# A change to a kernel

A Trainium2 kernel in Tile for eight cores. Each change is traced through the code before it is run; then its result is given, and at the end why.

## The inputs

From the reference program:

~~~python
kernel_name = 'mk_macaron_d1_jaxref_r8_247ae2'
~~~

The reference program's inputs, by name, type and shape, before any split over the cores:

~~~text
L0_attn_x: bfloat16 [32, 256, 128]
L0_attn_Wq: bfloat16 [128, 128]
L0_attn_bq: bfloat16 [128]
L0_attn_Wk: bfloat16 [128, 128]
L0_attn_Wv: bfloat16 [128, 128]
L0_attn_bv: bfloat16 [128]
L0_attn_Wo: bfloat16 [128, 128]
L0_attn_bo: bfloat16 [128]
L0_ffn_shared_gate: bfloat16 [256, 128]
L0_ffn_shared_up: bfloat16 [256, 128]
L0_ffn_shared_down: bfloat16 [128, 256]
L0_ffn_gate_w: bfloat16 [8, 128, 256]
L0_ffn_up_w: bfloat16 [8, 128, 256]
L0_ffn_down_w: bfloat16 [8, 256, 128]
L0_ffn_router_w: bfloat16 [8, 128]
L0_ffn_routing_bias: bfloat16 [8]
~~~

## The kernel

This version passes the check below.

~~~python
import numpy as np
from contextlib import ExitStack
import concourse.bass as bass
import concourse.tile as tile
from concourse import mybir
from concourse.masks import make_identity
F32 = mybir.dt.float32
BF = mybir.dt.bfloat16
U32 = mybir.dt.uint32
AF = mybir.ActivationFunctionType
OP = mybir.AluOpType
PSUM = bass.MemoryType.PSUM
DRAM = bass.MemoryType.DRAM
P = 128
E = 8
NB = 4
TB = 256
SC = 8.0 ** -0.25
def input_shard_spec():
    return {"L0_attn_x": (("core_a", "core_b", "hbm"), None, None)}
def kernel(tc, ins, outs):
    nc = tc.nc
    out = outs[0]
    x = ins["L0_attn_x"]
    with ExitStack() as ctx:
        cst = ctx.enter_context(tc.tile_pool(name="cst", bufs=1))
        wk = ctx.enter_context(tc.tile_pool(name="wk", bufs=2))
        hp = ctx.enter_context(tc.tile_pool(name="hp", bufs=4))
        psA = ctx.enter_context(tc.tile_pool(name="psA", bufs=1, space=PSUM))
        psG = ctx.enter_context(tc.tile_pool(name="psG", bufs=2, space=PSUM))
        psM = ctx.enter_context(tc.tile_pool(name="psM", bufs=2, space=PSUM))
        drp = ctx.enter_context(tc.tile_pool(name="drp", bufs=4, space=DRAM))
        ident = cst.tile([P, P], BF, name="ident")
        make_identity(nc, ident[:])
        mhalf = cst.tile([P, 8], F32, name="mhalf")
        nc.gpsimd.memset(mhalf[:], -0.5)
        wrm = cst.tile([P, 1], F32, name="wrm")
        nc.scalar.activation(wrm[:], mhalf[:, 0:1], AF.Silu)
        onesf = cst.tile([P, P], BF, name="onesf")
        nc.gpsimd.memset(onesf[:], 1.0)
        zer = cst.tile([P, P], BF, name="zer")
        nc.gpsimd.memset(zer[:], 0.0)
        iot = cst.tile([P, E], F32, name="iot")
        for e in range(E):
            nc.gpsimd.memset(iot[:, e:e + 1], float(e))
        xb = cst.tile([P, NB, 2, P], BF, name="xb")
        def load_x(b0, n):
            nc.sync.dma_start(
                out=xb[:, b0:b0 + n, :, :].rearrange("p b j h -> p b (j h)"),
                in_=x[b0:b0 + n, :, :].rearrange("b (p j) h -> p b (j h)", j=2))
        load_x(0, 1)
        rw = cst.tile([E, P], BF, name="rw")
        nc.scalar.dma_start(out=rw[:], in_=ins["L0_ffn_router_w"][:, :])
        sgu = cst.tile([P, 4, P], BF, name="sgu")
        nc.scalar.dma_start(out=sgu[:, 0:2, :], in_=ins["L0_ffn_shared_gate"][:, :].rearrange("(c p) h -> p c h", p=P))
        nc.sync.dma_start(out=sgu[:, 2:4, :], in_=ins["L0_ffn_shared_up"][:, :].rearrange("(c p) h -> p c h", p=P))
        biasb = cst.tile([P, E], BF, name="biasb")
        nc.scalar.dma_start(out=biasb[:], in_=ins["L0_ffn_routing_bias"][:].partition_broadcast(P))
        gw = cst.tile([P, E, 256], BF, name="gw")
        uw = cst.tile([P, E, 256], BF, name="uw")
        dw = cst.tile([P, E, 2, P], BF, name="dw")
        sdn = cst.tile([P, 256], BF, name="sdn")
        def load_w(t, name, c):
            es = slice(4 * c, 4 * c + 4)
            if t is dw:
                nc.sync.dma_start(out=t[:, es, :, :], in_=ins[name][es, :, :].rearrange("e (c i) h -> i e c h", i=P))
            else:
                nc.sync.dma_start(out=t[:, es, :], in_=ins[name][es, :, :].rearrange("e h i -> h e i"))
        load_w(gw, "L0_ffn_gate_w", 0)
        load_x(1, 1)
        load_w(gw, "L0_ffn_gate_w", 1)
        nc.sync.dma_start(out=sdn[:], in_=ins["L0_ffn_shared_down"][:, :])
        load_w(uw, "L0_ffn_up_w", 0)
        load_w(dw, "L0_ffn_down_w", 0)
        load_w(uw, "L0_ffn_up_w", 1)
        load_x(2, 2)
        load_w(dw, "L0_ffn_down_w", 1)
        wqn = cst.tile([P, 4, P], BF, name="wqn")
        for i, n in enumerate(("Wq", "Wk", "Wv", "Wo")):
            nc.sync.dma_start(out=wqn[:, i, :], in_=ins["L0_attn_" + n][:, :])
        bq = cst.tile([P, 1], BF, name="bq")
        nc.sync.dma_start(out=bq[:], in_=ins["L0_attn_bq"][:].rearrange("(d o) -> d o", o=1))
        rows = cst.tile([P, 2 * P + E], BF, name="rows")
        nc.gpsimd.memset(rows[:], 0.0)
        sel0 = cst.tile([P, P], BF, name="sel0")
        nc.gpsimd.memset(sel0[:], 0.0)
        nc.gpsimd.memset(sel0[0:1, :], 1.0)
        nc.sync.dma_start(out=rows[0:1, 0:P], in_=ins["L0_attn_bv"][:].unsqueeze(0))
        nc.sync.dma_start(out=rows[0:1, P:2 * P], in_=ins["L0_attn_bo"][:].unsqueeze(0))
        nc.sync.dma_start(out=rows[0:1, 2 * P:], in_=ins["L0_ffn_routing_bias"][:].unsqueeze(0))
        maskd = nc.inline_tensor(np.kron(np.eye(16), np.ones((8, 8))).astype(np.float32), name="bdmask")
        mask = cst.tile([P, P], F32, name="mask")
        nc.sync.dma_start(out=mask[:], in_=maskd[:, :])
        evs = [cst.tile([P, 8, TB], BF, name=f"ev{b}") for b in range(NB)]
        ET = mybir.EngineType
        cc = ctx.enter_context(tc.collective(replica_groups=[list(range(8))], shared_outs=[t[:] for t in evs], sems=NB))
        ctx.enter_context(tc.manual_schedule(engines={ET.PE, ET.Activation, ET.DVE, ET.Pool}))
        rhl = cst.tile([P, 3, E], BF, name="rhl")
        rT = rhl[:, 2, :]
        sg = cst.tile([P, 256], BF, name="sg")
        su = cst.tile([P, 256], BF, name="su")
        sd = cst.tile([P, 2, P], BF, name="sd")
        tkq = cst.tile([P, 4, P], BF, name="tkq")
        wts = {"Wq": tkq[:, 0, :], "kv": tkq[:, 1:3, :].rearrange("p c h -> p (c h)"), "Wo": tkq[:, 3, :]}
        bqs = cst.tile([P, 1], F32, name="bqs")
        wt8 = cst.tile([E, TB], BF, name="wt8")
        accs = [psA.tile([P, 2, 2, P], F32, name=f"acc{k}", tag=f"acc{k}") for k in range(2)]
        opened = [False, False]
        def A(b):
            return accs[b // 2][:, b % 2, :, :]
        def acc_mm(b, o, lhsT, rhs, stop=False):
            nc.tensor.matmul(o, lhsT=lhsT, rhs=rhs, start=not opened[b // 2], stop=stop, skip_group_check=True)
            opened[b // 2] = True
        class Buf:
            def __init__(self, pool=None, shape=None, dt=None, tag=None, bufs=1, obj=None):
                self.pool, self.shape, self.dt, self.tag, self.bufs, self.obj = pool, shape, dt, tag, bufs, obj
                self.uses = []
            def __getitem__(self, k):
                return self.obj[k]
        class Task:
            pass
        tasks = []
        def task(eng, dur, prio, fn, R=(), W=(), A_=(), extra=0.0, fixed=None):
            t = Task()
            t.eng, t.dur, t.prio, t.fn, t.extra, t.fixed = eng, dur, prio, fn, extra, fixed
            t.deps, t.allocs, t.fin, t.idx = set(), [], None, len(tasks)
            for kind, bs in (("R", R), ("W", W), ("A", A_)):
                for bf in bs:
                    for k2, t2 in bf.uses:
                        if (kind == "R" and k2 != "R") or kind == "W" or (kind == "A" and k2 != "A"):
                            t.deps.add(t2)
                    if bf.obj is None and not bf.uses:
                        t.allocs.append(bf)
                    bf.uses.append((kind, t))
            t.deps.discard(t)
            tasks.append(t)
            return t
        LAT = {("ACT", "DVE"): .142, ("ACT", "PE"): .163, ("DVE", "ACT"): .128, ("DVE", "DVE"): .127,
               ("DVE", "PE"): .149, ("DVE", "POOL"): .155, ("PE", "ACT"): .197, ("PE", "DVE"): .196,
               ("POOL", "DVE"): .07, ("POOL", "PE"): .098, ("POOL", "ACT"): .08, ("POOL", "POOL"): .104,
               ("PE", "PE"): 0.0}
        def lat(e1, e2):
            return LAT.get((e1, e2), .15)
        def run_schedule():
            free = {}
            rings = {}
            waiting = {t: len(t.deps) for t in tasks}
            succ = {t: [] for t in tasks}
            for t in tasks:
                for d in t.deps:
                    succ[d].append(t)
            cand = {}
            def release(t):
                t.ready = max([0.0] + [d.fin + d.extra + lat(d.eng, t.eng) for d in t.deps])
                cand.setdefault(t.eng, []).append(t)
            for t in tasks:
                if not waiting[t]:
                    release(t)
            left = len(tasks)
            while left:
                best = None
                for e, lst in cand.items():
                    f = free.get(e, 0.0)
                    eb = None
                    for t in lst:
                        r = t.ready
                        ok = True
                        for bf in t.allocs:
                            ring = rings.get(bf.tag, ())
                            if len(ring) >= bf.bufs:
                                for _, u in ring[-bf.bufs].uses:
                                    if u.fin is None:
                                        ok = False
                                        break
                                    r = max(r, u.fin + lat(u.eng, e))
                            if not ok:
                                break
                        if not ok:
                            continue
                        st = max(r, f)
                        key = (st, t.prio, t.idx)
                        if eb is None or key < eb[0]:
                            eb = (key, t)
                    if eb is not None and (best is None or eb[0] < best[0]):
                        best = eb
                assert best is not None, "schedule deadlock"
                (st, _, _), t = best
                cand[t.eng].remove(t)
                for bf in t.allocs:
                    rings.setdefault(bf.tag, []).append(bf)
                    bf.obj = bf.pool.tile(bf.shape, bf.dt, name=bf.tag, tag=bf.tag, bufs=bf.bufs)
                t.st = st
                t.fin = t.fixed if t.fixed is not None else st + t.dur * (1.6 if t.eng == "PE" and st < 5.1 else 1.0)
                if t.fixed is None:
                    free[t.eng] = t.fin
                t.fn()
                left -= 1
                for u in succ[t]:
                    waiting[u] -= 1
                    if not waiting[u]:
                        release(u)
        def loaded(obj, at):
            bf = Buf(obj=obj)
            task(f"L{len(tasks)}", 0, 0, lambda: None, W=[bf], fixed=at)
            return bf
        def persist(obj):
            return Buf(obj=obj)
        def wkb(tag, shape, dt=F32, bufs=3):
            return Buf(wk, shape, dt, tag, bufs)
        def psb(tag, shape, dt):
            return Buf(psM if tag == "m" else psG, shape, dt, tag, 2)
        bx = [loaded(xb, t) for t in (2.0, 4.3, 8.8, 8.8)]
        brw = loaded(rw, 2.4)
        bsgu = loaded(sgu, 4.1)
        bbias = loaded(biasb, 4.4)
        bgw = [loaded(gw, 3.8), loaded(gw, 5.3)]
        bsd0 = loaded(sdn, 5.5)
        buw = [loaded(uw, 6.2), loaded(uw, 8.4)]
        bdw = [loaded(dw, 7.6), loaded(dw, 10.2)]
        bwqn = loaded(wqn, 11.0)
        bmsc = loaded(rows, 12.8)
        bready = loaded(onesf, 1.5)
        brhl, bsg, bsu, bsd, btkq, bbqs, bwt8 = (persist(o) for o in (rhl, sg, su, sd, tkq, bqs, wt8))
        bA = [persist(accs[b // 2]) for b in range(NB)]
        xTs, xrs, ws, xuses = {}, {}, {}, {}
        def transT(prio, src, bsrc, tag, bufs, pstag="m"):
            ps = psb(pstag, [P, TB], BF)
            xT = wkb(tag, [P, TB], BF, bufs)
            def f():
                for j in range(2):
                    nc.tensor.transpose(ps[:, j * P:(j + 1) * P], src(j), ident[:])
            task("PE", .14, prio, f, R=[bsrc], W=[ps])
            task("ACT", .264, prio, lambda: nc.scalar.copy(xT[:], ps[:]), R=[ps], W=[xT])
            return xT
        def stats(pr, src, bsrc):
            mv = wkb("mv", [P, 2, 2], bufs=4)
            st = [wkb("st", [P, 6], bufs=8) for _ in range(2)]
            ve = wkb("ve", [P, 2], bufs=4)
            rs = wkb("rs", [P, 2], bufs=6)
            for j in range(2):
                task("DVE", .2, pr(), lambda j=j: nc.vector.bn_stats(st[j][:], src(j)), R=[bsrc], W=[st[j]])
            for j in range(2):
                task("DVE", .075, pr(), lambda j=j: nc.vector.bn_aggr(mv[:, j, :], st[j][:]), R=[st[j]], A_=[mv])
            task("DVE", .07, pr(), lambda: nc.vector.tensor_scalar(ve[:], mv[:, :, 1], 1e-5, None, OP.add), R=[mv], W=[ve])
            task("POOL", .664, pr(), lambda: nc.gpsimd.tensor_tensor(rs[:], ve[:], mhalf[:, :2], OP.pow), R=[ve], W=[rs])
            return mv, rs
        def layernorm(pr, b, tag, bufs):
            src = lambda j: A(b)[:, j, :]
            mv, rs = stats(pr, src, bA[b])
            nm = wkb("nm", [P, 2], bufs=4)
            task("DVE", .071, pr(), lambda: nc.vector.scalar_tensor_tensor(nm[:], mv[:, :, 0], -1.0, rs[:], OP.mult, OP.mult),
                 R=[mv, rs], W=[nm])
            xn = wkb("xn", [P, 2, P], BF)
            for j in range(2):
                task("ACT", .344, pr(), lambda j=j: nc.scalar.activation(
                    xn[:, j, :], src(j), AF.Identity, bias=nm[:, j:j + 1], scale=rs[:, j:j + 1]), R=[bA[b], nm, rs], A_=[xn])
            return transT(pr(), lambda j: xn[:, j, :], xn, tag, bufs), rs
        def route(pr, lg, tag):
            sh = [P, 2, E]
            def T(n, s, dt=F32):
                return wkb(n + tag, s, dt)
            sl, rl, p, mx, ix = T("sl", sh), T("rl", sh), T("p", sh), T("mx", [P, 2, 8]), T("ix", [P, 2, 8], U32)
            s, r, wn, o0, o1, w = T("s_", [P, 2]), T("r_", [P, 2]), T("wn", [P, 2, 2]), T("o0", sh), T("o1", sh), T("w", [P, E, 2], BF)
            o = [o0, o1]
            task("ACT", .107, pr(), lambda: nc.scalar.activation(sl[:], lg[:], AF.Silu), R=[lg], W=[sl])
            task("DVE", .169, pr(), lambda: nc.vector.reciprocal(rl[:], lg[:]), R=[lg], W=[rl])
            task("DVE", .085, pr(), lambda: nc.vector.tensor_tensor(p[:], sl[:], rl[:], OP.mult), R=[sl, rl], W=[p])
            for j in range(2):
                task("DVE", .077, pr(), lambda j=j: nc.vector.max(mx[:, j, :], p[:, j, :]), R=[p], A_=[mx])
            for j in range(2):
                task("DVE", .077, pr(), lambda j=j: nc.vector.max_index(ix[:, j, :], mx[:, j, :], p[:, j, :]), R=[p, mx], A_=[ix])
            task("DVE", .071, pr(), lambda: nc.vector.tensor_tensor(s[:], mx[:, :, 0], mx[:, :, 1], OP.add), R=[mx], W=[s])
            for k in range(2):
                task("DVE", .085, pr(), lambda k=k: nc.vector.tensor_tensor(
                    o[k][:], iot[:].unsqueeze(1).broadcast_to(sh), ix[:, :, k:k + 1].broadcast_to(sh), OP.is_equal),
                    R=[ix], W=[o[k]])
            task("DVE", .081, pr(), lambda: nc.vector.reciprocal(r[:], s[:]), R=[s], W=[r])
            task("DVE", .073, pr(), lambda: nc.vector.scalar_tensor_tensor(
                wn[:], mx[:, :, 0:2], 0.5, r[:].unsqueeze(2).broadcast_to([P, 2, 2]), OP.mult, OP.mult), R=[mx, r], W=[wn])
            en, ev = ("POOL", nc.gpsimd) if tag != "p0" else ("DVE", nc.vector)
            for k in range(2):
                task(en, .17 if en == "POOL" else .085, pr(), lambda k=k: ev.tensor_tensor(
                    o[k][:], o[k][:], wn[:, :, k:k + 1].broadcast_to(sh), OP.mult), R=[wn], W=[o[k]])
            task(en, .174 if en == "POOL" else .085, pr(), lambda: ev.tensor_tensor(w[:].rearrange("p e j -> p j e"), o0[:], o1[:], OP.add),
                 R=[o0, o1], W=[w])
            return w
        def bcast(pr, w):
            ps = psb("m", [P, TB], BF)
            wt = wkb("wt", [2 * E, P], BF)
            wb = wkb("wb", [P, E, TB], BF, 4)
            task("PE", .07, pr(), lambda: nc.tensor.transpose(ps[:2 * E, :P], w[:].rearrange("p e j -> p (e j)"), ident[:]),
                 R=[w], W=[ps])
            task("ACT", .158, pr(), lambda: nc.scalar.copy(wt[:], ps[:2 * E, :P]), R=[ps], W=[wt])
            def f():
                wd = drp.tile([2 * E, P], BF, name="wd", tag="wd")
                nc.sync.dma_start(out=wd[:, :], in_=wt[:])
                for c in range(2):
                    nc.sync.dma_start(out=wb[:, 4 * c:4 * c + 4, :],
                                      in_=wd[8 * c:8 * c + 8, :].rearrange("a b -> (a b)").partition_broadcast(P))
            task("SP", 3.0, pr(), f, R=[wt], W=[wb], extra=2.3)
            return wb
        def logits1(pr, xr, rs, tag):
            lgp = psb("m", [P, 2, E], F32)
            def f():
                for k in range(2):
                    for q in range(2):
                        nc.tensor.matmul(lgp[:, k, :], lhsT=xr[:, k * P:(k + 1) * P], rhs=rhl[:, q, :],
                                         start=(q == 0), stop=(q == 1))
            task("PE", .15, pr(), f, R=[xr, brhl], W=[lgp])
            l0 = wkb("l0" + tag, [P, 2, E])
            l1 = wkb("l1" + tag, [P, 2, E])
            for k in range(2):
                task("DVE", .138, pr(), lambda k=k: nc.vector.scalar_tensor_tensor(
                    l0[:, k, :], lgp[:, k, :], rs[:, k:k + 1], biasb[:], OP.mult, OP.add), R=[lgp, rs, bbias], A_=[l0])
            task("DVE", .077, pr(), lambda: nc.vector.tensor_scalar(l1[:], l0[:], 1e-12, None, OP.add), R=[l0], W=[l1])
            return l1
        def ramp(a0, step):
            c = [a0 - step]
            def pr():
                c[0] += step
                return c[0]
            return pr
        def fill():
            acc_mm(3, A(3), zer[:], onesf[:].unsqueeze(1).broadcast_to([P, 2, P]))
        def init_acc(b):
            def f():
                for j in range(2):
                    acc_mm(b, A(b)[:, j, :], ident[:], xb[:, b, j, :])
            return f
        for _ in range(44):
            task("PE", .131, 1000, fill, R=[bready], A_=[bA[3]])
        pr = ramp(-50.0, 0.01)
        mv0, rs0 = stats(pr, lambda j: xb[:, 0, j, :], bx[0])
        rst, rmv = wkb("rst", [E, 6], bufs=1), wkb("rmv", [E, 2], bufs=1)
        rhi, rlo = wkb("rhi", [E, P], BF, 1), wkb("rlo", [E, P], BF, 1)
        task("DVE", .2, -48, lambda: nc.vector.bn_stats(rst[:], rw[:]), R=[brw], W=[rst])
        task("DVE", .075, -48, lambda: nc.vector.bn_aggr(rmv[:], rst[:]), R=[rst], W=[rmv])
        xr0 = transT(-49, lambda j: xb[:, 0, j, :], bx[0], "xr", 4, "u")
        xn0 = wkb("xn", [P, 2, P], BF)
        for j in range(2):
            task("DVE", .223, -49, lambda j=j: nc.vector.tensor_scalar(
                xn0[:, j, :], xb[:, 0, j, :], mv0[:, j, 0:1], rs0[:, j:j + 1], OP.subtract, OP.mult),
                R=[bx[0], mv0, rs0], A_=[xn0])
        task("DVE", .163, -48, lambda: nc.vector.tensor_scalar(rhi[:], rw[:], rmv[:, 0:1], None, OP.subtract), R=[brw, rmv], W=[rhi])
        task("DVE", .263, -48, lambda: nc.vector.scalar_tensor_tensor(rlo[:], rw[:], rmv[:, 0:1], rhi[:], OP.subtract, OP.subtract),
             R=[brw, rmv, rhi], W=[rlo])
        task("PE", .14, -20, init_acc(0), R=[bx[0]], A_=[bA[0]])
        sgp = psb("g", [P, 4, P], BF)
        def f():
            for i in range(4):
                nc.tensor.transpose(sgp[:, i, :], sgu[:, i, :], ident[:])
        task("PE", .28, -45, f, R=[bsgu], W=[sgp])
        task("ACT", .264, -45, lambda: nc.scalar.copy(sg[:], sgp[:, 0:2, :].rearrange("p c h -> p (c h)")), R=[sgp], W=[bsg])
        task("ACT", .264, -44, lambda: nc.scalar.copy(su[:], sgp[:, 2:4, :].rearrange("p c h -> p (c h)")), R=[sgp], W=[bsu])
        xTs[(0, 0)] = transT(-49, lambda j: xn0[:, j, :], xn0, "xTf1", 4)
        rps = psb("u", [P, 3, E], BF)
        def f():
            for i, t in enumerate((rhi, rlo, None)):
                nc.tensor.transpose(rps[:, i, :], t[:] if t is not None else rw[:], ident[:E, :E])
        task("PE", .2, -47, f, R=[rhi, rlo, brw], W=[rps])
        task("DVE", .08, -47, lambda: nc.vector.tensor_copy(rhl[:], rps[:]), R=[rps], W=[brhl])
        pr = ramp(-40.0, 0.01)
        w0 = route(pr, logits1(pr, xr0, rs0, "p0"), "p0")
        wt8p = psb("m", [E, 2, P], BF)
        def f():
            for j in range(2):
                nc.tensor.transpose(wt8p[:, j, :], w0[:, :, j], ident[:])
        task("PE", .14, -30, f, R=[w0], W=[wt8p])
        task("DVE", .198, -30, lambda: nc.vector.tensor_copy(wt8[:], wt8p[:].rearrange("e j t -> e (j t)")), R=[wt8p], W=[bwt8])
        ws[(0, 0)] = None
        sdp = psb("m", [P, 2, P], BF)
        def f():
            for c in range(2):
                nc.tensor.transpose(sdp[:, c, :], sdn[:, c * P:(c + 1) * P], ident[:])
        task("PE", .14, -2, f, R=[bsd0], W=[sdp])
        task("ACT", .264, -2, lambda: nc.scalar.mul(sd[:], sdp[:], 0.5), R=[sdp], W=[bsd])
        def pro(b, pr):
            task("PE", .14, pr(), init_acc(b), R=[bx[b]], A_=[bA[b]])
            xT, rs = layernorm(pr, b, "xTf1", 4)
            xTs[(0, b)] = xT
            xr = transT(pr(), lambda j: xb[:, b, j, :], bx[b], "xr", 4)
            ws[(0, b)] = bcast(pr, route(pr, logits1(pr, xr, rs, "p1"), "m"))
        pro(1, ramp(-3.0, 0.15))
        pro(2, ramp(2.0, 0.25))
        pro(3, ramp(9.0, 0.3))
        awp = psb("m", [P, 4, P], BF)
        def f():
            for i in range(4):
                nc.tensor.transpose(awp[:, i, :], wqn[:, i, :], ident[:])
        task("PE", .28, 7, f, R=[bwqn], W=[awp])
        task("ACT", .478, 7, lambda: nc.scalar.copy(tkq[:], awp[:]), R=[awp], W=[btkq])
        task("DVE", .07, 7, lambda: nc.vector.tensor_scalar(bqs[:], bq[:], SC, None, OP.mult), R=[bwqn], W=[bbqs])
        def mid(b, pr):
            xT, _ = layernorm(pr, b, "xTm", 3)
            qp, kp = psb("m", [P, TB], F32), psb("m", [P, 2, 256], F32)
            pq0, pq = wkb("pq0", [P, TB], BF), wkb("pq", [P, TB], BF)
            k0, k1, v1 = wkb("k0", [P, 2, P], BF), wkb("k1", [P, 2, P], BF), wkb("v1", [P, 2, P], BF)
            task("PE", .131, pr(), lambda: nc.tensor.matmul(qp[:], lhsT=wts["Wq"], rhs=xT[:], start=True, stop=True),
                 R=[xT, btkq], W=[qp])
            task("ACT", .358, pr(), lambda: nc.scalar.activation(pq0[:], qp[:], AF.Silu, bias=bqs[:], scale=SC), R=[qp, bbqs], W=[pq0])
            def f():
                for j in range(2):
                    nc.tensor.matmul(kp[:, j, :], lhsT=xT[:, j * P:(j + 1) * P], rhs=wts["kv"],
                                     start=(j == 0), stop=False, skip_group_check=True)
                nc.tensor.matmul(kp[:, :, P:256], lhsT=sel0[:], rhs=rows[:, 0:P].unsqueeze(1).broadcast_to([P, 2, P]),
                                 start=False, stop=True, skip_group_check=True)
            task("PE", .4, pr(), f, R=[xT, btkq, bmsc], W=[kp])
            task("ACT", .264, pr(), lambda: nc.scalar.activation(k0[:], kp[:, :, 0:P], AF.Silu, scale=SC), R=[kp], W=[k0])
            task("ACT", .264, pr(), lambda: nc.scalar.copy(v1[:], kp[:, :, P:256]), R=[kp], W=[v1])
            task("DVE", .135, pr(), lambda: nc.vector.tensor_scalar(pq[:], pq0[:], 1.0, None, OP.add), R=[pq0], W=[pq])
            task("DVE", .135, pr(), lambda: nc.vector.tensor_scalar(k1[:], k0[:], 1.0, None, OP.add), R=[k0], W=[k1])
            pkv, mp = psb("m", [P, P], F32), psb("m", [P, P], F32)
            kvm, ms = wkb("kvm", [P, P], BF), wkb("ms", [P, P], BF)
            def f():
                for j in range(2):
                    nc.tensor.matmul(pkv[:], lhsT=v1[:, j, :], rhs=k1[:, j, :], start=(j == 0), stop=(j == 1))
            task("PE", .14, pr(), f, R=[v1, k1], W=[pkv])
            task("DVE", .202, pr(), lambda: nc.vector.tensor_tensor(kvm[:], pkv[:], mask[:], OP.mult), R=[pkv, bmsc], W=[kvm])
            task("PE", .07, pr(), lambda: nc.tensor.matmul(mp[:], lhsT=kvm[:], rhs=wts["Wo"], start=True, stop=True),
                 R=[kvm, btkq], W=[mp])
            task("ACT", .158, pr(), lambda: nc.scalar.copy(ms[:], mp[:]), R=[mp], W=[ms])
            def f():
                acc_mm(b, A(b), sel0[:], rows[:, P:2 * P].unsqueeze(1).broadcast_to([P, 2, P]))
                for j in range(2):
                    acc_mm(b, A(b)[:, j, :], pq[:, j * P:(j + 1) * P], ms[:])
            task("PE", .27, pr(), f, R=[pq, ms, bmsc], A_=[bA[b]])
            xT2, _ = layernorm(pr, b, "xTf2", 4)
            xTs[(1, b)] = xT2
            lgp = psb("m", [P, 2, E], F32)
            lg = wkb("lgm", [P, 2, E])
            def f():
                for j in range(2):
                    nc.tensor.matmul(lgp[:, j, :], lhsT=xT2[:, j * P:(j + 1) * P], rhs=rT, start=(j == 0), stop=False,
                                     skip_group_check=True)
                nc.tensor.matmul(lgp[:], lhsT=sel0[:], rhs=rows[:, 2 * P:].unsqueeze(1).broadcast_to([P, 2, E]),
                                 start=False, stop=True, skip_group_check=True)
            task("PE", .15, pr(), f, R=[xT2, brhl, bmsc], W=[lgp])
            task("DVE", .08, pr(), lambda: nc.vector.tensor_scalar(lg[:], lgp[:], 1e-12, None, OP.add), R=[lgp], W=[lg])
            ws[(1, b)] = bcast(pr, route(pr, lg, "m"))
        def fin(b):
            ob = persist(cst.tile([P, TB], BF, name=f"ob{b}"))
            task("ACT", .264, 200, lambda: nc.scalar.copy(ob[:].rearrange("p (j h) -> p j h", j=2), A(b)), R=[bA[b]], W=[ob])
            ev = persist(evs[b])
            def f():
                inc = cc.remote_dma_broadcast_einops(evs[b][:], ob[:], remote_sem=cc.sems[b], repeat="R p f -> S p R f")
                cc.wait_inc(cc.sems[b], inc, acquire=[evs[b][:]])
            task("POOL", .1, 200, f, R=[ob], W=[ev], extra=2.6)
            task("SP", .5, 200, lambda: nc.sync.dma_start(
                out=out[:, :, :].rearrange("(r b) (p j) h -> b p r (j h)", b=4, j=2)[b], in_=evs[b][:]), R=[ev])
        def unit(n, f_, b, e):
            xT = xTs[(f_, b)]
            g = psb("g", [P, 2, TB], F32)
            u = psb("u", [P, 2, TB], F32)
            s = Buf(hp, [P, 2, TB], BF, "s", 10)
            h = Buf(hp, [P, 2, TB], BF, "h", 4)
            if e < 0:
                bg, bu, bd = [bsg], [bsu], [bsd]
            else:
                c = e // 4
                bg, bu, bd = [bgw[c]], [buw[c]], [bdw[c]]
                k = e // 2
                if (f_, b, k) not in xuses:
                    xu = Buf(hp, [P, 2, TB], BF, "xu", 6)
                    xuses[(f_, b, k)] = xu
                    xi = lambda: xT[:].unsqueeze(1).broadcast_to([P, 2, TB])
                    wb = ws[(f_, b)]
                    if wb is None:
                        bc = psb("m", [P, 2, TB], F32)
                        def fb():
                            for i in range(2):
                                nc.tensor.matmul(bc[:, i, :], lhsT=ident[0:E, 2 * k + i:2 * k + i + 1].broadcast_to([E, P]),
                                                 rhs=wt8[:], start=True, stop=True)
                        task("PE", .262, n - 5, fb, R=[bwt8], W=[bc])
                        if k < 2:
                            task("DVE", .602, n - 5, lambda: nc.vector.tensor_tensor(xu[:], xi(), bc[:], OP.mult), R=[bc, xT], W=[xu])
                        else:
                            wbe = wkb("wbe", [P, 2, TB], BF, 2)
                            task("ACT", .478, n - 5, lambda: nc.scalar.copy(wbe[:], bc[:]), R=[bc], W=[wbe])
                            task("POOL", 1.107, n - 5, lambda: nc.gpsimd.tensor_tensor(xu[:], xi(), wbe[:], OP.mult), R=[wbe, xT], W=[xu])
                    else:
                        task("POOL", 1.107, n - 3, lambda: nc.gpsimd.tensor_tensor(xu[:], xi(), wb[:, 2 * k:2 * k + 2, :], OP.mult),
                             R=[wb, xT], W=[xu])
                xu = xuses[(f_, b, k)]
            def fg():
                gl = sg[:] if e < 0 else gw[:, e, :]
                for c in range(2):
                    nc.tensor.matmul(g[:, c, :], lhsT=gl[:, c * P:(c + 1) * P], rhs=xT[:], start=True, stop=True)
            t = task("PE", .262, n - 2, fg, R=[xT] + bg, W=[g])
            order(t, "g")
            task("ACT", .478, n - 2, lambda: nc.scalar.activation(s[:], g[:], AF.Silu), R=[g], W=[s])
            def fu():
                ul = su[:] if e < 0 else uw[:, e, :]
                r = xT[:] if e < 0 else xu[:, e % 2, :]
                for c in range(2):
                    nc.tensor.matmul(u[:, c, :], lhsT=ul[:, c * P:(c + 1) * P], rhs=r, start=True, stop=True)
            t = task("PE", .262, n, fu, R=([xT] if e < 0 else [xu]) + bu, W=[u])
            order(t, "u")
            task("DVE", .602, n, lambda: nc.vector.tensor_tensor(h[:], s[:], u[:], OP.mult), R=[s, u], W=[h])
            def fd():
                for c in range(2):
                    dl = sd[:, c, :] if e < 0 else dw[:, e, c, :]
                    for j in range(2):
                        acc_mm(b, A(b)[:, j, :], h[:, c, j * P:(j + 1) * P], dl, stop=(f_ == 1 and e == E - 1 and c == 1))
            task("PE", .264, n - 1, fd, R=[h] + bd, A_=[bA[b]])
        prev = {}
        def order(t, k):
            if k in prev:
                t.deps.add(prev[k])
            prev[k] = t
        n = 0
        for f_ in range(2):
            for b in range(NB):
                for e in range(-1, E):
                    unit(n, f_, b, e)
                    n += 1
                if f_ == 0:
                    mid(b, ramp(n, 0.35))
                else:
                    fin(b)
        run_schedule()
        import sys, collections
        bs = collections.defaultdict(collections.Counter)
        for t in tasks:
            if t.fixed is None:
                bs[t.eng][int(t.st // 5)] += t.dur
        for e in bs:
            print("PRED", e, round(sum(bs[e].values()),1), [int(bs[e][k] * 20) for k in range(20)], file=sys.stderr)
        print("PRED END", max(t.fin for t in tasks), file=sys.stderr)
~~~

## The check

Each version is built for the chip and then run in the instruction-level simulator with its race detector on. The run must end, and the outputs must be finite and agree with the reference within bounds. A version can fail by a data race, a semaphore race, a deadlock, NaN or inf, wrong values, a read of memory that it has not written, or a refusal by the build. The simulator fills memory that was never written with NaN and refuses most reads of bytes that still belong to an earlier tile. Tile gives a tile its slot at its first write; tiles of one tag take their slots in the order in which the code first writes them, while other ready work may be reordered; a deadlock over slots is found when the kernel is built.

## Change 1, to the kernel above

~~~diff
--- before.py
+++ after.py
@@ -189,7 +189,6 @@
                 for bf in t.allocs:
                     rings.setdefault(bf.tag, []).append(bf)
                     bf.obj = bf.pool.tile(bf.shape, bf.dt, name=bf.tag, tag=bf.tag, bufs=bf.bufs)
-                t.st = st
                 t.fin = t.fixed if t.fixed is not None else st + t.dur * (1.6 if t.eng == "PE" and st < 5.1 else 1.0)
                 if t.fixed is None:
                     free[t.eng] = t.fin
@@ -242,7 +241,7 @@
             for j in range(2):
                 task("DVE", .075, pr(), lambda j=j: nc.vector.bn_aggr(mv[:, j, :], st[j][:]), R=[st[j]], A_=[mv])
             task("DVE", .07, pr(), lambda: nc.vector.tensor_scalar(ve[:], mv[:, :, 1], 1e-5, None, OP.add), R=[mv], W=[ve])
-            task("POOL", .664, pr(), lambda: nc.gpsimd.tensor_tensor(rs[:], ve[:], mhalf[:, :2], OP.pow), R=[ve], W=[rs])
+            task("POOL", .664, pr(), lambda: nc.gpsimd.tensor_scalar(rs[:], mv[:, :, 1], 1e-5, -0.5, OP.add, OP.pow), R=[ve], W=[rs])
             return mv, rs
         def layernorm(pr, b, tag, bufs):
             src = lambda j: A(b)[:, j, :]
@@ -518,11 +517,3 @@
                 else:
                     fin(b)
         run_schedule()
-        import sys, collections
-        bs = collections.defaultdict(collections.Counter)
-        for t in tasks:
-            if t.fixed is None:
-                bs[t.eng][int(t.st // 5)] += t.dur
-        for e in bs:
-            print("PRED", e, round(sum(bs[e].values()),1), [int(bs[e][k] * 20) for k in range(20)], file=sys.stderr)
-        print("PRED END", max(t.fin for t in tasks), file=sys.stderr)
~~~

### Trace

1. Hunks in order.
   - `t.st = st` is removed. It is a Python attribute of a scheduler task and touches no chip memory.
   - In `stats`, the Pool instruction that writes `rs` ([P, 2] fp32, tag "rs", 6 slots) changes from `tensor_tensor(rs, ve, mhalf[:, :2], pow)` to `tensor_scalar(rs, mv[:, :, 1], 1e-5, -0.5, add, pow)`. Its declared uses stay `R=[ve], W=[rs]`, so `mv` (tag "mv", 4 slots) gains a Pool reader that the Python planner does not list.
   - The trailing print block goes: `bs`, the loops over `t.st`, and two stderr prints.

2. Does anything else read `t.st`? The selection loop uses the local `st` in `key = (st, t.prio, t.idx)`, in `(st, _, _), t = best` and in `t.fin = ... st + t.dur`. The only attribute reads were `int(t.st // 5)` in the removed block. `sys` and `collections` were imported there and used nowhere else. Both hunks are inert, and planner durations are unchanged, so the emitted order is the same as before.

3. Arithmetic. Before: `ve = var + 1e-5`, then `rs = ve ** -0.5`, with `mhalf` filled by `memset(mhalf[:], -0.5)`. After: op0 add with 1e-5, then op1 pow with -0.5, so (var + 1e-5) ** -0.5. `mv[:, j, :]` holds mean at index 0 and variance at index 1, and `nm` takes `mv[:, :, 0]` as the mean, so index 1 is the variance. The value is the same up to rounding.

4. Operands. `mv` is [P, 2, 2] fp32, so `mv[:, :, 1]` is [P, 2] with step 2 elements (8 bytes), starting 4 bytes into the tile. That is element aligned. `rs[:]` is [P, 2]. Both come from the SBUF pool `wk`, so Pool's lack of PSUM access is not involved. Even in `layernorm`, where the source is the PSUM accumulator, `bn_stats` on DVE reads it and Pool sees only `mv`. Pow already ran on Pool, and the two-op immediate form is the one used on DVE by `xn0` with pointer scalars. The Trainium skill does not list ALU operations per Pool instruction; no printed line makes this form illegal.

5. Is `mv` written before Pool reads it? The `ve` task has `R=[mv]`, and both `bn_aggr` tasks are A uses of `mv`, so `ve` depends on both. The `rs` task depends on `ve`. Emission for any block is therefore aggr j=0, aggr j=1, `ve`, `rs`. `mv.obj` exists by then, because the first aggr carries the alloc. At the machine level the DVE-to-Pool order comes from Tile's tracking of the operands actually accessed, which sees `mv` in the new instruction, not the planner's `R` list. No unwritten bytes are read.

6. Can an `mv` slot be re-tiled before the unlisted Pool read is emitted? Slot 0 is first reused by the fifth `mv`, and the planner requires every listed use of the first to have `fin`. For `mv0` the listed uses include the two `xn0` tasks, which have `R=[bx[0], mv0, rs0]` and so follow the Pool task. For every `layernorm` they include `nm`, with `R=[mv, rs]`, which also follows. This holds for the first reuse, a middle one in `mid`, and the last `layernorm`. Each old Pool read is thus issued before the new tile exists, and Tile's release counts all accessors, so the new `bn_aggr` waits for it.

7. Could that extra wait close a cycle? DVE's new aggr waits for an earlier Pool instruction. That instruction waits only for earlier DVE aggrs and for the `rs` slot's old readers, all emitted earlier. Every edge points backward in the one emission sequence, so no ring forms.

8. `ve` now has a writer and no chip reader. Its planner uses are the DVE write and the `rs` task, so its four slots still rotate. Successive writes all come from DVE with tracked order. A dead [P, 2] write harms nothing. `mhalf` is still read by the `wrm` activation.

9. Space and semaphores are unchanged: no tile, tag or `bufs` is altered, and the collective lines are untouched. Pool works partition by partition on data written by DVE, so no Pool-to-Pool hazard across cores arises.

10. Weighing: the riskiest access is Pool's read of `mv[:, :, 1]` missing from `R`. It is closed by `R=[mv, rs]` on `nm` and `R=[bx[0], mv0, rs0]` on `xn0`, together with Tile's own tracking. The remaining doubt is whether the build takes add then pow on Pool. The forecast is a pass.

Verdict before the run: it passes the check (chance of passing: 90 in 100).

### Result

The version was refused by the build.

~~~text
AssertionError: tensor_scalar on nc.gpsimd: op0=add and op1=pow must each be one of bypass, add, subtract, mult, max, min, is_equal, is_gt, is_ge, is_le, is_lt, the Pool engine's TENSOR_SCALAR op set (neuron-cc: NCC_IXCG966 "Instruction engine check failed (Pool)"; a bit-vector op pair is a Vector-engine-only form there, NCC_IBIR766). not_equal and the bit-vector ops run on nc.vector.tensor_scalar; divide, pow, mod and abs_max on neither engine's tensor_scalar
~~~

## Why change 1 failed

Another version passed the same check. Against the failing version (the hunks that bear on the fault; 9 others are left out):

~~~diff
--- before.py
+++ after.py
@@ -241,7 +241,7 @@
             for j in range(2):
                 task("DVE", .075, pr(), lambda j=j: nc.vector.bn_aggr(mv[:, j, :], st[j][:]), R=[st[j]], A_=[mv])
             task("DVE", .07, pr(), lambda: nc.vector.tensor_scalar(ve[:], mv[:, :, 1], 1e-5, None, OP.add), R=[mv], W=[ve])
-            task("POOL", .664, pr(), lambda: nc.gpsimd.tensor_scalar(rs[:], mv[:, :, 1], 1e-5, -0.5, OP.add, OP.pow), R=[ve], W=[rs])
+            task("POOL", .664, pr(), lambda: nc.gpsimd.tensor_tensor(rs[:], ve[:], mhalf[:, :2], OP.pow), R=[ve], W=[rs])
             return mv, rs
         def layernorm(pr, b, tag, bufs):
             src = lambda j: A(b)[:, j, :]
~~~

The build stops at the instruction that change 1 put into `stats`: `nc.gpsimd.tensor_scalar(rs[:], mv[:, :, 1], 1e-5, -0.5, OP.add, OP.pow)`. The message requires op0 and op1 of a Pool `tensor_scalar` each to be in a fixed set: bypass, add, subtract, mult, max, min and five comparisons. `add` is in it; `pow` is not. The message adds that `pow` runs on neither engine's `tensor_scalar`, so moving the instruction to DVE would not have helped. This rule comes from the message alone; no skill page lists the operations.

Tasks run their `fn` in `run_schedule`, so the assertion is raised as the first such Pool task is emitted. That is likely the `stats` call on `xb[:, 0, j, :]`, which is given the lowest priorities, from `ramp(-50.0, 0.01)`. Every later `layernorm` contains the same form.

The passing version goes back to `nc.gpsimd.tensor_tensor(rs[:], ve[:], mhalf[:, :2], OP.pow)`: the DVE `tensor_scalar` adds 1e-5 into `ve`, and `pow` runs as a two-tensor operation against the -0.5 constants. The unsupported instruction is gone, so this is a cure and not a silenced check. The same `OP.pow` on Pool was accepted there because the set in the message is that of Pool's `tensor_scalar`, not of every instruction on Pool.

On a chip. The build refuses this version, so no program exists and nothing reaches a chip.

The trace in hindsight. Step 4 went wrong. It read "Pow already ran on Pool, and the two-op immediate form is the one used on DVE by `xn0`" and took legality from two different instructions. The first was a `tensor_tensor`; the second was a DVE `tensor_scalar` with `OP.subtract, OP.mult`. Neither shows `pow` accepted in a Pool `tensor_scalar`. The step then closed on the absence of a printed prohibition.

The printed code carried a hint: the kernel spends a separate DVE add, a buffer `ve` and a constant tile `mhalf` on something that one two-op instruction would do, and no `tensor_scalar` in it uses `pow`. That should have lowered the confidence, though only knowledge of the operation set settles it. Step 10 did name this doubt, yet ranked the undeclared read of `mv` above it.

Steps 2, 3 and 5 to 9 agree with the printed code as far as it goes; whether their orderings hold in this version is not run.

To carry over. When a change moves an operation from `tensor_tensor` to `tensor_scalar`, check each of op0 and op1 against the set that this instruction accepts on this engine; the same operation in another instruction there proves nothing.
